# A change to a kernel

A Trainium2 kernel in Tile. Each change is traced through the code before it is run; then its result is given, and at the end why.

## The inputs

The reference program's inputs, by name, type and shape:

~~~text
r_batch_user: int32 [16384, 69]
r_batch_label: int32 [16384, 1]
L0_rec_emb: float32 [100001, 96]
L0_rec_W1: float32 [384, 64]
L0_rec_b1: float32 [64]
L0_rec_a1: float32 [64]
L0_rec_W2: float32 [64, 16]
L0_rec_b2: float32 [16]
L0_rec_W3: float32 [16, 1]
L0_rec_b3: float32 [1]
L0_rec_Wf1: float32 [1056, 200]
L0_rec_bf1: float32 [200]
L0_rec_af1: float32 [200]
L0_rec_Wf2: float32 [200, 80]
L0_rec_bf2: float32 [80]
L0_rec_af2: float32 [80]
L0_rec_Wf3: float32 [80, 1]
L0_rec_bf3: float32 [1]
L0_rec_window: float32 [10, 69]
~~~

## The kernel

This version passes the check below.

~~~python
from contextlib import ExitStack
import numpy as np
import concourse.bass as bass
import concourse.tile as tile
from concourse import mybir
from concourse._compat import with_exitstack
from concourse.masks import make_identity
F32 = mybir.dt.float32
TOK,DONE,TAIL,POOLED,ACC,CUR,PT={},set(),set(),set(),{},{},{}
I32 = mybir.dt.int32
U8 = mybir.dt.uint8
AF = mybir.ActivationFunctionType
ALU = mybir.AluOpType
PSUM = bass.MemoryType.PSUM
P = 128
B, F, E, G = 16384, 69, 96, 10
ITEM_NUM = 100000
H1, H2 = 64, 16
D1, D2 = 200, 80
DH = D1 // 2
BLK = 512
NBLK = B // BLK
FM = 64
NTAIL = F - FM
NS = BLK // FM
NMAIN = BLK // NS
NCH = NMAIN + NTAIL
NQ = BLK // P
NT = NCH * 4
NCOL = NT + NQ
NPAIR = NBLK * NCH // 2
S_DICE = float(1.0 / np.sqrt(1.0 + 1e-9))
S_BN = float(1.0 / np.sqrt(1.0 + 1e-5))
POOL_LAG = 10
NIDS = 4
EARLY = 20
CLOSE = 8
ROW_BYTES = 4 * E
SLOT = 3
SP_CHUNKS = [2 * (10 * s + 8) + 1 for s in range(109)]
SP_RING = 4
ACT_CHUNKS = [2 * (8 * s + 11) for s in range(136)]
ACT_RING = 3
ACT_ROWS = 16
ACT_STEPS = -(-P // ACT_ROWS)
SINGLES = SP_CHUNKS + ACT_CHUNKS
NSB = (len(SINGLES) + P - 1) // P
NSEM = 8
RING_BYTES = 4096
TAIL_AT = [48 + 5 * f for f in range(NTAIL)]
def chunk_of(c):
    n, k = divmod(c, NCH)
    if n == NBLK - 1:
        if k >= EARLY:
            k = NMAIN + k - EARLY if k < EARLY + NTAIL else k - NTAIL
    elif k in TAIL_AT:
        k = NMAIN + TAIL_AT.index(k)
    else:
        k -= sum(at < k for at in TAIL_AT)
    return n, k
class Pack:
    def __init__(self, **shapes):
        self.places, self.width = {}, 0
        for name, (row, n, m) in shapes.items():
            self.places[name] = slice(row, row + n), slice(self.width, self.width + m)
            self.width += m
    def of(self, tile, name):
        p, c = self.places[name]
        return tile[p, c]
    def fill(self, **values):
        t = np.zeros((P, self.width), np.float32)
        for name, v in values.items():
            p, c = self.places[name]
            t[p, c] = v
        return t
NEAR = Pack(
    W1=(0, E, 4 * H1),
    b1=(E, 1, H1),
    a1=(0, P, 1),
    W2T=(0, H2, 2 * H1),
    W3=(0, H2, 1),
    b2=(0, H2, 1),
    b3=(0, P, 1),
    wtile=(0, P, 2 * G),
)
FAR = Pack(
    wrow=(0, E, NTAIL * G),
    Wf1=(0, E, (G + 1) * D1),
    Wf2=(0, DH, 2 * D2),
    Wf3=(0, D2, 1),
    bf1=(0, DH, 2),
    af1=(0, DH, 2),
    bf2=(0, D2, 1),
    af2=(0, D2, 1),
    bf3=(0, P, 1),
)
@with_exitstack
def rec_kernel(
    ctx: ExitStack,
    tc: tile.TileContext,
    idx0: bass.AP,
    idx: bass.AP,
    emb: bass.AP,
    rows: bass.AP,
    single_rows: bass.AP,
    near: bass.AP,
    far: bass.AP,
    out: bass.AP,
    ring: bass.AP,
):
    nc = tc.nc
    row_bytes = rows.bitcast(U8).rearrange("(o n) k -> o (n k)", o=1)
    const = ctx.enter_context(tc.tile_pool(name="const", bufs=1))
    ipool = ctx.enter_context(tc.tile_pool(name="ipool", bufs=2))
    upool = ctx.enter_context(tc.tile_pool(name="upool", bufs=17))
    tpool = ctx.enter_context(tc.tile_pool(name="tpool", bufs=4))
    ypool = ctx.enter_context(tc.tile_pool(name="ypool", bufs=7))
    rpool = ctx.enter_context(tc.tile_pool(name="rpool", bufs=2))
    bpool = ctx.enter_context(tc.tile_pool(name="bpool", bufs=2))
    xpool = ctx.enter_context(tc.tile_pool(name="xpool", bufs=1))
    def by_field(ap):
        return ap.rearrange("e (s o) -> e s o", o=1).to_broadcast([ap.shape[0], NS, FM])
    ids = {0: const.tile([P, NCOL], I32, name="ids0")}
    nc.sync.dma_start(out=ids[0], in_=idx0)
    def load_ids(n):
        t = ipool.tile([P, NIDS, NCOL], I32, tag="ids", name=f"ids{n}")
        nc.sync.dma_start(out=t.rearrange("p b n -> p (b n)"), in_=idx[(n - 1) // NIDS])
        for k in range(NIDS):
            ids[n + k] = t[:, k, :]
    offsets = const.tile([P, NSB, P], I32, name="offsets")
    nc.sync.dma_start(out=offsets.rearrange("p b r -> p (b r)"), in_=single_rows)
    nc.vector.tensor_scalar(offsets, offsets, 3, None, ALU.mult)
    nc.vector.tensor_scalar(offsets, offsets, 7, None, ALU.logical_shift_left)
    wn = const.tile([P, NEAR.width], F32, name="wn")
    nc.sync.dma_start(out=wn, in_=near)
    wf = const.tile([P, FAR.width], F32, name="wf")
    nc.sync.dma_start(out=wf, in_=far)
    ident = const.tile([P, P], F32, name="ident")
    make_identity(nc, ident)
    w1 = NEAR.of(wn, "W1").rearrange("e (k h) -> e k h", h=H1)
    Cq = const.tile([E + 1, H1], F32, name="Cq")
    nc.vector.tensor_add(Cq[0:E, :], w1[:, 0, :], w1[:, 2, :])
    nc.vector.tensor_copy(Cq[E : E + 1], NEAR.of(wn, "b1"))
    Wp = w1[:, 3, :]
    As = [const.tile([P, NMAIN // 4, H1], F32, name=f"A{i}") for i in range(2)]
    nc.vector.tensor_sub(As[0][0:E, 0, :], w1[:, 1, :], w1[:, 2, :])
    nc.vector.tensor_copy(As[0][0:E, 1:, :], As[0][0:E, 0:1, :].to_broadcast([E, NMAIN // 4 - 1, H1]))
    nc.vector.tensor_copy(As[1][0:E], As[0][0:E])
    A = As[0][0:E, 0, :]
    uTs = [[const.tile([P, 512], F32, name=f"uT{v}_{i}") for i in range(3)] for v in range(4)]
    def ones():
        for i in range(3):
            for v in range(4):
                nc.vector.tensor_copy(
                    uTs[v][i][E:P, :].rearrange("e (s f) -> e s f", f=FM),
                    by_field(ident[E:P, E + v * NS : E + (v + 1) * NS]),
                )
    qTs = []
    for i in range(2):
        t = const.tile([E + 1, BLK], F32, name=f"qT{i}")
        nc.vector.memset(t[E : E + 1, :], 1.0)
        qTs.append(t)
    a1c = NEAR.of(wn, "a1")
    na1c = const.tile([P, 1], F32, name="na1c")
    nc.vector.tensor_scalar(na1c, a1c, -1.0, 1.0, ALU.mult, ALU.add)
    w3 = NEAR.of(wn, "W3")
    w3b = const.tile([H2, E], F32, name="w3b")
    nc.vector.tensor_copy(w3b, w3.to_broadcast([H2, E]))
    b2m = const.tile([H2, P], F32, name="b2m")
    nc.vector.tensor_copy(b2m, NEAR.of(wn, "b2").to_broadcast([H2, P]))
    v2 = const.tile([P, 32], F32, name="v2")
    nc.vector.memset(v2, 0.0)
    vrep = const.tile([P, E], F32, name="vrep")
    bb = const.tile([P, 1], F32, name="bb")
    R = NEAR.of(wn, "wtile")
    wr = FAR.of(wf, "wrow").rearrange("e (f g) -> e f g", g=G)
    wf1 = FAR.of(wf, "Wf1").rearrange("e (k n) -> e k n", n=D1)
    wf2 = FAR.of(wf, "Wf2").rearrange("e (k n) -> e k n", n=D2)
    wf3 = FAR.of(wf, "Wf3")
    bf1c = [FAR.of(wf, "bf1")[:, i : i + 1] for i in range(2)]
    af1c = [FAR.of(wf, "af1")[:, i : i + 1] for i in range(2)]
    bf2c = FAR.of(wf, "bf2")
    af2c = FAR.of(wf, "af2")
    bf3c = FAR.of(wf, "bf3")
    res = const.tile([P, NBLK * NQ], F32, name="res")
    def dice_weights(b, a, name):
        sb, sa, sna = (const.tile(list(b.shape), F32, name=f"{name}_{k}") for k in range(3))
        nc.vector.tensor_scalar_mul(sb, b, S_BN * S_DICE)
        nc.vector.tensor_scalar_mul(sa, a, S_BN)
        nc.vector.tensor_scalar(sna, a, -S_BN, S_BN, ALU.mult, ALU.add)
        return sb, sa, sna
    dice1 = [dice_weights(b, a, f"dice1_{i}") for i, (b, a) in enumerate(zip(bf1c, af1c))]
    dice2 = dice_weights(bf2c, af2c, "dice2")
    with tc.tile_pool(name="prep_ps", bufs=1, space=PSUM) as pps:
        pv = pps.tile([P, E], F32, name="pv")
        nc.tensor.matmul(pv, NEAR.of(wn, "W2T"), w3b, start=True, stop=True)
        nc.vector.tensor_copy(vrep, pv)
        for i in range(2):
            nc.vector.tensor_copy(v2[i * H1 : (i + 1) * H1, i : i + 1], pv[i * H1 : (i + 1) * H1, 0:1])
        pb = pps.tile([P, 1], F32, name="pb")
        nc.tensor.matmul(pb, b2m, w3, start=True, stop=True)
        nc.vector.tensor_add(bb, pb, NEAR.of(wn, "b3"))
    ps_tr = ctx.enter_context(tc.tile_pool(name="ps_tr", bufs=4, space=PSUM))
    ps_h = ctx.enter_context(tc.tile_pool(name="ps_h", bufs=2, space=PSUM))
    ps_x = ctx.enter_context(tc.tile_pool(name="ps_x", bufs=1, space=PSUM))
    ps_acc = ctx.enter_context(tc.tile_pool(name="ps_acc", bufs=1, space=PSUM))
    shared = ps_acc.tile([P, 512], F32, tag="shared", name="shared")
    sets = shared[0:E, 0:320].rearrange("e (k j s g) -> e k j s g", k=2, j=2, g=G)
    def place(b, n):
        start = 320 + 32 * (b // 4 % 5) + 8 * (b % 4)
        return shared[:, start : start + 8 * n].rearrange("p (t k j) -> p t k j", t=4, j=2)
    V = const.tile([E, NTAIL, D1], F32, name="V")
    def tail_weights(f):
        nc.vector.tensor_scalar_mul(V[:, f, :], wf1[:, 0, :], wr[:, f, 0:1])
        for g in range(1, G):
            nc.vector.scalar_tensor_tensor(
                V[:, f, :], wf1[:, g, :], wr[:, f, g : g + 1], V[:, f, :], ALU.mult, ALU.add
            )
    def gather(table, dst, index):
        nc.gpsimd.indirect_dma_start(
            out=dst,
            out_offset=None,
            in_=table,
            in_offset=bass.IndirectOffsetOnAxis(ap=index, axis=0),
        )
    places = {}
    class Singles:
        def __init__(self, name, engine, kind, chunks, first, buffers, group):
            self.name, self.engine, self.kind, self.group = name, engine, kind, group
            self.chunks, self.first, self.buffers = chunks, first, buffers
            self.sems = [tc.alloc_semaphore(f"{name}{k}") for k in range(NSEM)]
            self.given = [0] * NSEM
        def load(self, s, start):
            i, stop = self.first + s, min(P, start + self.group)
            _, values = nc.values_load_multi_w_load_instructions(
                offsets[i % P : i % P + 1, i // P, start:stop],
                engines=[self.kind],
                min_val=0,
                max_val=ITEM_NUM * ROW_BYTES,
                skip_runtime_bounds_check_because="offsets of rows of the table",
            )
            self.values = dict(enumerate(values, start))
        def fetch(self, s, start, stop):
            b, k = self.buffers[s % len(self.buffers)], s % NSEM
            for r in range(start, stop):
                if r % self.group == 0:
                    self.load(s, r)
                d = self.engine.dma_start(
                    out=ring[r : r + 1, b], in_=row_bytes[:, bass.ds(self.values[r], ROW_BYTES)]
                ).then_inc(self.sems[k], 16)
                tc.no_tile_sem_insts.add(d.ins.name)
                tc.declare_no_dep(d.ins, group=f"ring{b}", reason="a buffer's readers have waited for its rows")
                fresh.setdefault(b, []).append(d.ins)
            if stop == P:
                for ins in fresh.pop(b):
                    tc.add_to_no_dep_group(f"ring{b}", ins)
                self.given[k] += 16 * P
                places[self.chunks[s]] = b, self.sems[k], self.given[k]
    fresh = {}
    def single(c, t):
        return places.get(c) if t == SLOT else None
    def wait_for_single(c, t):
        if single(c, t):
            nc.tensor.wait_ge(*single(c, t)[1:])
    def read_rows(op, out, u, c, t, other, **how):
        at = single(c, t)
        ins = op(out, ring[:, at[0]].bitcast(F32) if at else u[:, 4 * (c % 2) + t, :], other, **how)
        if at:
            tc.declare_no_dep(ins.ins, group=f"ring{at[0]}", reason="waited for by semaphore")
    def head_gather(n):
        q = bpool.tile([P, NQ, E], F32, tag="q", name=f"q{n}")
        for k in range(NQ):
            gather(emb, q[:, k, :], ids[n][:, NT + k : NT + k + 1])
        return q
    def head_turn(n, q):
        TOK['q',n%2]=n
        pq = ps_x.tile([E, BLK], F32, tag="x", name=f"pq{n}")
        for k in range(NQ):
            nc.tensor.transpose(pq[:, k * P : (k + 1) * P], q[:, k, :], ident)
        nc.vector.tensor_copy(qTs[n % 2][0:E, 0:BLK], pq)
    def head_rows(n, halves=(0, 1)):
        TOK['A',n%2]=n
        for h in halves:
            pc = ps_x.tile([P, NMAIN // 8, H1], F32, tag="x", name=f"pc{n}_{h}")
            for k in range(NMAIN // 8):
                x = (h * NMAIN // 8 + k) * 4 * NS
                nc.tensor.matmul(pc[E:P, k, :], qTs[n % 2][:, x : x + 4 * NS], Cq, start=True, stop=True)
            nc.scalar.copy(As[n % 2][E:P, h * NMAIN // 8 : (h + 1) * NMAIN // 8, :], pc[E:P])
    turns = [0] * 4
    def room(k):
        v = k % 4 if k < NMAIN else turns.index(min(turns))
        turns[v] += 1
        return uTs[v][turns[v] % len(uTs[v])]
    def fetch(i, between=None):
        u = upool.tile([P, 8, E], F32, tag="u", name=f"u{i}")
        uT = []
        quT = tpool.tile([E, 2, 512], F32, tag="quT", name=f"quT{i}")
        for j in range(2):
            if j == 1 and between:
                between()
            n, k = chunk_of(2 * i + j)
            ptr = ps_tr.tile([E, 512], F32, tag="tr", name=f"ptr{i}_{j}")
            for t in range(4):
                if single(2 * i + j, t):
                    wait_for_single(2 * i + j, t)
                else:
                    gather(rows, u[:, 4 * j + t, :], ids[n][:, 4 * k + t : 4 * k + t + 1])
                read_rows(nc.tensor.transpose, ptr[:, t * P : (t + 1) * P], u, 2 * i + j, t, ident)
            uT.append(room(k)); TOK[id(uT[-1])]=(i,j)
            nc.vector.tensor_copy(uT[j][0:E], ptr)
            q = qTs[n % 2][0:E]
            if k < NMAIN:
                nc.vector.tensor_tensor(
                    quT[:, j, :].rearrange("e (s f) -> e s f", f=FM),
                    ptr.rearrange("e (s f) -> e s f", f=FM),
                    by_field(q[:, k * NS : (k + 1) * NS]),
                    ALU.mult,
                )
            else:
                nc.vector.tensor_tensor(quT[:, j, :], ptr, q[:, 0:BLK], ALU.mult)
        return u, uT, quT
    def hidden(i, uT, quT):
        ph = ps_h.tile([P, 512], F32, tag="h", name=f"ph{i}")
        places = [chunk_of(2 * i + j) for j in range(2)]
        sums = [ph[j * H1 : (j + 1) * H1, :] for j in range(2)]
        for j in range(2): assert TOK[id(uT[j])]==(i,j)
        for (n,k) in places: assert ('q',n%2) in TOK and TOK['q',n%2]==n, (n,TOK); assert k>=NMAIN or TOK['A',n%2]==n
        for (n, k), p in zip(places, sums):
            if k >= NMAIN:
                nc.tensor.matmul(p, Cq, qTs[n % 2], start=True, stop=False)
        for j, ((n, k), p) in enumerate(zip(places, sums)):
            if k < NMAIN:
                nc.tensor.matmul(p, As[n % 2][:, k // 4, :], uT[j], start=True, stop=False)
            else:
                nc.tensor.matmul(p, A, uT[j][0:E], start=False, stop=False)
        for j, p in enumerate(sums):
            nc.tensor.matmul(p, Wp, quT[:, j, :], start=False, stop=True)
        y = ypool.tile([P, 512], F32, tag="y", name=f"y{i}")
        nc.scalar.activation(y, ph, AF.Sigmoid, scale=S_DICE)
        gates[i] = ph
        ys[i] = y
    def product(i):
        ph, y = gates.pop(i), ys[i]; DONE.add(i)
        nc.vector.scalar_tensor_tensor(y, y, na1c, ph, ALU.mult, ALU.mult)
        nc.vector.scalar_tensor_tensor(y, ph, a1c, y, ALU.mult, ALU.add)
    def attend(i, b, n):
        out = place(b, n); assert i in DONE; PT[b//4%5,i%4]=i
        for t in range(4):
            nc.tensor.matmul(out[:, t, i - b, :], ys[i][:, t * P : (t + 1) * P], v2[:, 0:2], start=True, stop=True)
    def attend_tail(i, j, y, uT):
        n, k = chunk_of(2 * i + j)
        pa = ps_x.tile([E, 512], F32, tag="x", name=f"pa{i}_{j}")
        assert TOK[id(uT[j])]==(i,j); assert not DONE or i in DONE; TAIL.add((n,k)); CUR['pre']=n
        nc.tensor.matmul(pa, vrep[j * H1 : (j + 1) * H1, :], y[j * H1 : (j + 1) * H1, :], start=True, stop=True)
        nc.vector.scalar_tensor_tensor(pres[n][:, k - NMAIN, :], pa, bb[0:E], uT[j][0:E], ALU.add, ALU.mult)
    def weigh(b, n):
        pt = place(b, n); assert all(PT[b//4%5,k%4]==k for k in range(b,b+n))
        rw = rpool.tile([P, 16, 2, 2 * G], F32, tag="rw", name=f"rw{b}")[:, 0 : 4 * n]
        for j in range(2):
            nc.vector.scalar_tensor_tensor(
                rw[:, :, j, :],
                pt.rearrange("p t k j -> p (t k) j")[:, :, j : j + 1].to_broadcast([P, 4 * n, 2 * G]),
                bb,
                R.rearrange("p (o g) -> p o g", o=1).to_broadcast([P, 4 * n, 2 * G]),
                ALU.add,
                ALU.mult,
            )
        for k in range(n):
            rws[b + k] = rw[:, k::n]
            ys.pop(b + k)
    def pool_sums(i):
        u, rw = us.pop(i), rws.pop(i)
        todo = [(j, *chunk_of(2 * i + j)) for j in range(2)]
        todo = [(j, n, k) for j, n, k in todo if k < NMAIN]
        if not todo:
            return
        pa = sets[:, i % 2]
        for j, n, k in todo:
            for t in range(4):
                read_rows(
                    nc.tensor.matmul,
                    pa[:, j, 2 * t : 2 * t + 2, :].rearrange("e n g -> e (n g)"),
                    u,
                    2 * i + j,
                    t,
                    rw[:, t, j, :],
                    start=True,
                    stop=True,
                )
        accs[i] = pa, todo; ACC[i%2]=i
    def pool_copy(i):
        if i not in accs:
            return
        pa, todo = accs.pop(i); POOLED.update((n,k) for j,n,k in todo); assert ACC[i%2]==i
        if len(todo) == 2:
            _, n, k = todo[0]
            nc.vector.tensor_copy(
                pooled[n][:, :, k * NS : (k + 2) * NS].rearrange("e g s -> e s g"),
                pa.rearrange("e j s g -> e (j s) g"),
            )
        else:
            j, n, k = todo[0]
            nc.vector.tensor_copy(
                pooled[n][:, :, k * NS : (k + 1) * NS].rearrange("e g s -> e s g"), pa[:, j]
            )
    def dice(x, g, p, b, weights):
        sb, sa, sna = weights
        nc.scalar.activation(g, p, AF.Sigmoid, bias=sb, scale=S_BN * S_DICE)
        nc.scalar.activation(g, g, AF.Identity, bias=sa, scale=sna)
        nc.vector.scalar_tensor_tensor(x, p, b, g, ALU.add, ALU.mult)
    KTOP = G + 1 + NTAIL
    def top1(n, cols, h, part, p1):
        if part == 0:
            banks, tag = (ps_tr, "tr") if n == NBLK - 1 and h == 1 else (ps_x, "x")
            p1 = banks.tile([DH, BLK], F32, tag=tag, name=f"p1_{n}_{h}_{cols.start}")[:, cols]
        for k in range(part * KTOP // 4, (part + 1) * KTOP // 4):
            if k < NTAIL: assert (n,NMAIN+k) in TAIL and CUR['pre']==n,(n,k)
            if k>NTAIL: assert all((n,m) in POOLED for m in range(cols.start//NS,cols.stop//NS)),(n,k,cols,[m for m in range(64) if (n,m) not in POOLED])
            if k==NTAIL: assert TOK['q',n%2]==n
            if k < NTAIL:
                w, x = V[:, k], pres[n][:, k, cols]
            elif k == NTAIL:
                w, x = wf1[:, G], qTs[n % 2][0:E, cols]
            else:
                w, x = wf1[:, k - NTAIL - 1], pooled[n][:, k - NTAIL - 1, cols]
            nc.tensor.matmul(p1, w[:, h * DH : (h + 1) * DH], x, start=(k == 0), stop=(k == KTOP - 1))
        if part < 3:
            return p1
        g1 = xpool.tile([DH, BLK], F32, tag="g1", name=f"g1_{n}_{h}_{cols.start}")[:, cols]
        dice(x1s[n][:, h, cols], g1, p1, bf1c[h], dice1[h])
    def top2(n, cols):
        x2 = xpool.tile([D2, BLK], F32, tag="x2", name=f"x2_{n}_{cols.start}")[:, cols]
        g2 = xpool.tile([DH, BLK], F32, tag="g1", name=f"g2_{n}_{cols.start}")[0:D2, cols]
        p2 = ps_x.tile([D2, BLK], F32, tag="x", name=f"p2_{n}_{cols.start}")[:, cols]
        for i in range(2):
            nc.tensor.matmul(p2, wf2[:, i, :], x1s[n][:, i, cols], start=(i == 0), stop=(i == 1))
        dice(x2, g2, p2, bf2c, dice2)
        return x2
    def top3(n, cols, x2):
        k0, k1 = cols.start // P, cols.stop // P
        p3 = shared[:, 480 + NQ * (n % 2) + k0 : 480 + NQ * (n % 2) + k1]
        for k in range(k1 - k0):
            nc.tensor.matmul(p3[:, k : k + 1], x2[:, k * P : (k + 1) * P], wf3, start=True, stop=True)
        nc.vector.tensor_scalar(res[:, n * NQ + k0 : n * NQ + k1], p3, bf3c, None, ALU.add)
    def store(n):
        p4 = ps_tr.tile([n, P], F32, tag="tr", name="p4")
        nc.tensor.transpose(p4, res[:, 0:n], ident)
        r = ypool.tile([P, 512], F32, tag="y", name="r")[0:n, 0:P]
        nc.vector.tensor_copy(r, p4)
        nc.sync.dma_start(out=out[0 : n * P].rearrange("(m p) o -> m (p o)", p=P), in_=r)
    def top3_last(x2):
        p3 = ps_x.tile([1, P], F32, tag="x", name="p3_last")
        nc.tensor.matmul(p3, wf3, x2, start=True, stop=True)
        r = ypool.tile([P, 512], F32, tag="y", name="r1")[0:1, 0:P]
        nc.vector.tensor_scalar(r, p3, bf3c[0:1], None, ALU.add)
        nc.sync.dma_start(out=out[B - P :].rearrange("p o -> o p"), in_=r)
    pooled, pres, x1s, x2s, qs, us, hs, ys, rws, p1s, gates, accs = ({} for _ in range(12))
    def top_steps(n, cols):
        def half(h, part):
            if n not in x1s:
                x1s[n] = xpool.tile([DH, 2, BLK], F32, tag="x1", name=f"x1_{n}")
            p1s[n] = top1(n, cols, h, part, p1s.get(n))
        steps = [lambda h=h, part=part: half(h, part) for h in range(2) for part in range(4)]
        steps.append(lambda: x2s.__setitem__(n, top2(n, cols)))
        if n * BLK + cols.stop < B:
            steps.append(lambda: top3(n, cols, x2s.pop(n)))
        else:
            steps.append(lambda: top3_last(x2s.pop(n)))
        return steps
    def rows_of(b, n):
        def work():
            for k in range(n):
                attend(b + k, b, n)
        return work
    def spread_of(b, n):
        return lambda: weigh(b, n)
    def pool_of(k):
        def work():
            pool_sums(k)
            pool_copy(k)
        return work
    def hidden_of(k):
        def work():
            hidden(k, *hs[k])
            product(k)
        return work
    def sums_of(k):
        return lambda: hidden(k, *hs[k])
    def product_of(k):
        return lambda: product(k)
    def tails_of(k):
        def work():
            uT = hs.pop(k)[0]
            for j in range(2):
                if chunk_of(2 * k + j)[1] >= NMAIN:
                    attend_tail(k, j, ys[k], uT)
        return work
    def fetch_of(k, between=()):
        def work():
            for j in range(2):
                n = chunk_of(2 * k + j)[0]
                if n not in pooled:
                    pooled[n] = bpool.tile([E, G, BLK], F32, tag="pooled", name=f"pooled{n}")
                    pres[n] = xpool.tile([E, NTAIL, BLK], F32, tag="pre", name=f"pre{n}")
            u, uT, quT = fetch(k, lambda: [w() for w in between])
            us[k], hs[k] = u, (uT, quT)
        return work
    plan = {}
    def at(step, *work):
        plan.setdefault(step, []).extend(work)
    by_sync = Singles("sp", nc.sync, mybir.EngineType.SP, SP_CHUNKS, 0, range(SP_RING), 32)
    for s, m in enumerate(SP_CHUNKS):
        at(max(0, m // 2 - 6), lambda s=s: by_sync.fetch(s, 0, P))
    by_scalar = Singles(
        "act",
        nc.scalar,
        mybir.EngineType.Activation,
        ACT_CHUNKS,
        len(SP_CHUNKS),
        range(SP_RING, SP_RING + ACT_RING),
        2 * ACT_ROWS,
    )
    turn = {}
    for s, m in enumerate(ACT_CHUNKS):
        for k in range(ACT_STEPS):
            turn.setdefault(m // 2 - 2 - ACT_STEPS + k, []).append((s, k * ACT_ROWS, min(P, (k + 1) * ACT_ROWS)))
    def scalar_rows(i):
        for s, start, stop in turn.get(i, []):
            by_scalar.fetch(s, start, stop)
    c = NPAIR - CLOSE
    e = c - CLOSE
    for i in range(e):
        if i >= 4:
            at(i, tails_of(i - 4))
        if i >= 2:
            at(i, sums_of(i - 2))
        at(i, lambda i=i: scalar_rows(i))
        for k in [i - 5] if i < e - 1 else [i - 5, i - 4]:
            if k >= 0:
                at(i, lambda k=k: attend(k, k - k % 4, 4))
        if i >= 3:
            at(i, product_of(i - 3))
        if i < e - 2:
            if i >= POOL_LAG:
                at(i, lambda k=i - POOL_LAG: pool_sums(k))
            if i > POOL_LAG:
                at(i, lambda k=i - POOL_LAG - 1: pool_copy(k))
        else:
            for k in {2: (-13, -12), 1: (-11, -10)}[e - i]:
                at(i, lambda k=k: pool_copy(e + k), lambda k=k: pool_sums(e + k + 1))
        at(i, fetch_of(i))
        if i >= 9 and (i - 9) % 4 == 0:
            at(i, lambda b=i - 9: weigh(b, 4))
        elif i == e - 1:
            at(i, lambda: weigh(e - 8, 4))
    at(e, product_of(e - 3), lambda: pool_copy(e - 9), tails_of(e - 4))
    for i in range(e, c):
        if (i - 3) % 4 == 3:
            at(i, rows_of(i - 6, 4))
        at(i, tails_of(i - 3))
        if (i - 4) % 4 == 3:
            at(i, spread_of(i - 7, 4))
        at(i, hidden_of(i - 2), lambda i=i: scalar_rows(i))
        for k in {0: (-16, -15), 1: (-14,), 2: (-13,), 3: (-12, -11), 4: (-10, -9), 7: (-8, -7)}.get(i - e, ()):
            at(i, pool_of(c + k))
        at(i, fetch_of(i))
    at(c, pool_of(c - 6), pool_of(c - 5), tails_of(c - 3), hidden_of(c - 2), fetch_of(c))
    at(c + 1, tails_of(c - 2), hidden_of(c - 1), fetch_of(c + 1))
    at(c + 2, rows_of(c - 4, 4), tails_of(c - 1), hidden_of(c), spread_of(c - 4, 4), pool_of(c - 4), fetch_of(c + 2))
    at(c + 3, pool_of(c - 3), pool_of(c - 2), hidden_of(c + 1), fetch_of(c + 3, [hidden_of(c + 2)]))
    at(c + 4, pool_of(c - 1), fetch_of(c + 4, [hidden_of(c + 3)]))
    at(c + 5, rows_of(c, 4), spread_of(c, 4), pool_of(c), fetch_of(c + 5, [hidden_of(c + 4)]))
    at(c + 6, pool_of(c + 1), pool_of(c + 2), fetch_of(c + 6, [hidden_of(c + 5)]))
    at(c + 7, pool_of(c + 3), rows_of(c + 4, 2), fetch_of(c + 7, [spread_of(c + 4, 2), hidden_of(c + 6)]))
    for n in range(NBLK):
        first, end = n * NCH // 2, ((n + 1) * NCH - 1) // 2
        if n > 0:
            if n % NIDS == 1:
                at(max(0, first - 50), lambda n=n: load_ids(n))
            at(first - 16, lambda n=n: qs.__setitem__(n, head_gather(n)))
            at(first - 13, lambda n=n: head_turn(n, qs.pop(n)))
            at(first - 11, lambda n=n: head_rows(n, [0]))
            at(first - 9, lambda n=n: head_rows(n, [1]))
        steps = [12, 12, 13, 13, 15, 15, 16, 16, 18, 20] if n < NBLK - 2 else [12, 12, 12, 12, 13, 13, 13, 13, 18, 19]
        if n < NBLK - 1:
            for step, work in zip(steps, top_steps(n, slice(0, BLK))):
                at(end + step, work)
    for f in range(NTAIL):
        at(2 + 2 * f, lambda f=f: tail_weights(f))
    quarter = [top_steps(NBLK - 1, slice(r * P, (r + 1) * P)) for r in range(NQ)]
    for s, step in enumerate([1, 1, 1, 2, 2, 2, 2, 3, 3, 3]):
        at(c - 8 + step, quarter[0][s])
    for s, step in enumerate([5, 5, 5, 5, 6, 6, 6, 6, 7, 9]):
        at(c - 8 + step, quarter[1][s])
    d = NPAIR
    at(d, pool_of(c + 4), hidden_of(c + 7), pool_of(c + 5), *quarter[2][0:4], rows_of(c + 6, 2), quarter[2][4])
    at(d, spread_of(c + 6, 2), *quarter[2][5:8], pool_of(c + 6), quarter[2][8], pool_of(c + 7))
    at(d, quarter[2][9], quarter[3][0], lambda: store(B // P - 1), *quarter[3][1:])
    with tc.manual_schedule():
        qs[0] = head_gather(0)
        head_turn(0, qs.pop(0))
        head_rows(0)
        ones()
        for i in range(NPAIR + 1):
            for work in plan.pop(i, []):
                work()
    assert not plan
    assert len(POOLED)==NBLK*NMAIN and len(TAIL)==NBLK*NTAIL,(len(POOLED),len(TAIL))
    print('VERIFIED')
def kernel(**inputs):
    import concourse.bacc as bacc
    from concourse.bass_utils import run_bass_kernel_spmd
    x = {k.removeprefix("L0_rec_").removeprefix("r_"): np.asarray(v) for k, v in inputs.items()}
    user = x["batch_user"].reshape(NBLK, BLK, F)
    main = user[:, :, :FM].reshape(NBLK, NMAIN * 4, P).transpose(0, 2, 1)
    tail = user[:, :, FM:].reshape(NBLK, NQ, P, NTAIL).transpose(0, 2, 3, 1).reshape(NBLK, P, NTAIL * NQ)
    labels = x["batch_label"].reshape(NBLK, NQ, P).transpose(0, 2, 1)
    window = x["window"]
    wtile = np.zeros((2, FM, 2, G), np.float32)
    for n in range(2):
        wtile[n, :, n, :] = window[:, :FM].T
    ids = np.concatenate([main, tail, labels], axis=2)
    groups = np.concatenate([ids[1:], ids[:1]], axis=0).reshape(-1, NIDS, P, NCOL)
    def side_by_side(a, n):
        return a.reshape(n, -1, a.shape[1]).transpose(1, 0, 2).reshape(-1, n * a.shape[1])
    singles = np.zeros((P, NSB, P), np.int32)
    for s, m in enumerate(SINGLES):
        n, k = chunk_of(m)
        singles[s % P, s // P] = ids[n][:, 4 * k + SLOT]
    arrays = {
        "idx0": ids[0],
        "idx": groups.transpose(0, 2, 1, 3).reshape(-1, P, NIDS * NCOL),
        "emb": x["emb"],
        "rows": np.concatenate([x["emb"][:ITEM_NUM], np.zeros((1, E), np.float32)], axis=0),
        "single_rows": singles.reshape(P, -1),
        "near": NEAR.fill(
            W1=side_by_side(x["W1"], 4),
            b1=x["b1"],
            a1=np.tile(x["a1"], 2)[:, None],
            W2T=np.tile(x["W2"].T, 2),
            W3=x["W3"],
            b2=x["b2"][:, None],
            b3=x["b3"],
            wtile=wtile.reshape(P, 2 * G),
        ),
        "far": FAR.fill(
            wrow=window[:, FM:].T.reshape(-1),
            Wf1=side_by_side(x["Wf1"], G + 1),
            Wf2=side_by_side(x["Wf2"], 2),
            Wf3=x["Wf3"],
            bf1=x["bf1"].reshape(2, DH).T,
            af1=x["af1"].reshape(2, DH).T,
            bf2=x["bf2"][:, None],
            af2=x["af2"][:, None],
            bf3=x["bf3"],
        ),
    }
    arrays = {f"in_{k}": np.ascontiguousarray(v) for k, v in arrays.items()}
    nc = bacc.Bacc("TRN2", target_bir_lowering=False, num_devices=1, dynamic_dma_scratch_size=RING_BYTES)
    args = [
        nc.dram_tensor(k, v.shape, mybir.dt.from_np(v.dtype), kind="ExternalInput").ap() for k, v in arrays.items()
    ]
    out = nc.dram_tensor("out_0", (B, 1), F32, kind="ExternalOutput").ap()
    ring = nc.alloc_sbuf_tensor("ring", [P, SP_RING + ACT_RING, ROW_BYTES], U8).ap()
    with tile.TileContext(nc) as tc:
        rec_kernel(tc, *args, out, ring)
    r = run_bass_kernel_spmd(nc, [arrays], core_ids=[0])
    return r.results[0]["out_0"]
~~~

## The check

Each version is built for the chip and then run in the instruction-level simulator with its race detector on. The run must end, and the outputs must be finite and agree with the reference within bounds. A version can fail by a data race, a semaphore race, a deadlock, NaN or inf, wrong values, a read of memory that it has not written, or a refusal by the build. The simulator fills memory that was never written with NaN and refuses most reads of bytes that still belong to an earlier tile. Tile gives a tile its slot at its first write; tiles of one tag take their slots in the order in which the code first writes them, while other ready work may be reordered; a deadlock over slots is found when the kernel is built.

## Change 1, to the kernel above

~~~diff
--- before.py
+++ after.py
@@ -35,13 +35,18 @@
 NIDS = 4
 EARLY = 20
 CLOSE = 8
+QUARTERS = [
+    [-12, -12, -11, -11, -10, -10, -9, -9, -8, -7],
+    [-5, -5, -5, -4, -3, -3, -3, -2, -1, 0],
+    [3, 3, 3, 4, 5, 5, 5, 6, 7],
+]
 ROW_BYTES = 4 * E
 SLOT = 3
-SP_CHUNKS = [2 * (10 * s + 8) + 1 for s in range(109)]
+SP_CHUNKS = [2 * (8 * s + 8) + 1 for s in range(136)]
 SP_RING = 4
-ACT_CHUNKS = [2 * (8 * s + 11) for s in range(136)]
+ACT_CHUNKS = [2 * (11 * s + 14) for s in range(98)]
 ACT_RING = 3
-ACT_ROWS = 16
+ACT_ROWS = 12
 ACT_STEPS = -(-P // ACT_ROWS)
 SINGLES = SP_CHUNKS + ACT_CHUNKS
 NSB = (len(SINGLES) + P - 1) // P
@@ -459,7 +464,7 @@
         def half(h, part):
             if n not in x1s:
                 x1s[n] = xpool.tile([DH, 2, BLK], F32, tag="x1", name=f"x1_{n}")
-            p1s[n] = top1(n, cols, h, part, p1s.get(n))
+            p1s[n, h] = top1(n, cols, h, part, p1s.get((n, h)))
         steps = [lambda h=h, part=part: half(h, part) for h in range(2) for part in range(4)]
         steps.append(lambda: x2s.__setitem__(n, top2(n, cols)))
         if n * BLK + cols.stop < B:
@@ -518,7 +523,7 @@
         ACT_CHUNKS,
         len(SP_CHUNKS),
         range(SP_RING, SP_RING + ACT_RING),
-        2 * ACT_ROWS,
+        3 * ACT_ROWS,
     )
     turn = {}
     for s, m in enumerate(ACT_CHUNKS):
@@ -528,50 +533,58 @@
         for s, start, stop in turn.get(i, []):
             by_scalar.fetch(s, start, stop)
     c = NPAIR - CLOSE
-    e = c - CLOSE
-    for i in range(e):
+    f = c - 40
+    pooled_to = 0
+    for i in range(c - 12):
         if i >= 4:
             at(i, tails_of(i - 4))
         if i >= 2:
             at(i, sums_of(i - 2))
         at(i, lambda i=i: scalar_rows(i))
-        for k in [i - 5] if i < e - 1 else [i - 5, i - 4]:
+        for k in [i - 5] if i < f else [i - 5, i - 4] if i == f else [i - 4]:
             if k >= 0:
-                at(i, lambda k=k: attend(k, k - k % 4, 4))
+                at(i, lambda k=k: attend(k, k - k % 4, 4) if k < f - 8 else attend(k, k - k % 2, 2))
         if i >= 3:
             at(i, product_of(i - 3))
-        if i < e - 2:
-            if i >= POOL_LAG:
-                at(i, lambda k=i - POOL_LAG: pool_sums(k))
-            if i > POOL_LAG:
-                at(i, lambda k=i - POOL_LAG - 1: pool_copy(k))
-        else:
-            for k in {2: (-13, -12), 1: (-11, -10)}[e - i]:
-                at(i, lambda k=k: pool_copy(e + k), lambda k=k: pool_sums(e + k + 1))
+        pools = range(pooled_to, max(pooled_to, i - (POOL_LAG if i < f else max(7, POOL_LAG - 1 - (i - f) // 6)) + 1))
+        at(i, *[lambda k=k: pool_copy(k) for k in copies] if i else [])
+        at(i, *[lambda k=k: pool_sums(k) for k in pools])
+        copies = pools
+        pooled_to = max(pooled_to, pools.stop)
         at(i, fetch_of(i))
-        if i >= 9 and (i - 9) % 4 == 0:
+        if i < f and i >= 9 and (i - 9) % 4 == 0:
             at(i, lambda b=i - 9: weigh(b, 4))
-        elif i == e - 1:
-            at(i, lambda: weigh(e - 8, 4))
-    at(e, product_of(e - 3), lambda: pool_copy(e - 9), tails_of(e - 4))
-    for i in range(e, c):
-        if (i - 3) % 4 == 3:
-            at(i, rows_of(i - 6, 4))
-        at(i, tails_of(i - 3))
-        if (i - 4) % 4 == 3:
-            at(i, spread_of(i - 7, 4))
-        at(i, hidden_of(i - 2), lambda i=i: scalar_rows(i))
-        for k in {0: (-16, -15), 1: (-14,), 2: (-13,), 3: (-12, -11), 4: (-10, -9), 7: (-8, -7)}.get(i - e, ()):
-            at(i, pool_of(c + k))
+        elif i >= f and i % 2 == 0:
+            at(i, *[lambda b=b: weigh(b, 2) for b in ([i - 8, i - 6] if i == f else [i - 6])])
+    quarter = [top_steps(NBLK - 1, slice(r * P, (r + 1) * P)) for r in range(NQ)]
+    for i in range(c - 12, NPAIR):
+        band = i - 3 if (i - c) % 2 and i > c - 11 else None
+        if i == c - 12:
+            at(i, *[lambda k=k: pool_copy(k) for k in copies], product_of(c - 15), pool_of(c - 19), tails_of(c - 16), tails_of(c - 15), hidden_of(c - 14), spread_of(c - 18, 2))
+        elif i == c - 11:
+            at(i, pool_of(c - 18), tails_of(c - 14), rows_of(c - 16, 4))
+        elif i == c - 10:
+            at(i, pool_of(c - 17), pool_of(c - 16), pool_of(c - 15))
+        elif i == c - 9:
+            at(i, pool_of(c - 14))
+        elif i == c - 8:
+            at(i, pool_of(c - 13), pool_of(c - 12))
+        elif i == c - 7:
+            at(i, pool_of(c - 11))
+        elif band is None:
+            at(i, pool_of(i - 4), pool_of(i - 3))
+        if band is not None:
+            at(i, rows_of(band, 2))
+        if i > c - 12:
+            at(i, tails_of(i - 2))
+        at(i, hidden_of(i - 1), lambda i=i: scalar_rows(i))
+        if i == c - 11:
+            at(i, spread_of(c - 16, 4))
+        if band is not None:
+            at(i, spread_of(band, 2))
+        for r, steps in enumerate(QUARTERS):
+            at(i, *[work for step, work in zip(steps, quarter[r]) if c + step == i])
         at(i, fetch_of(i))
-    at(c, pool_of(c - 6), pool_of(c - 5), tails_of(c - 3), hidden_of(c - 2), fetch_of(c))
-    at(c + 1, tails_of(c - 2), hidden_of(c - 1), fetch_of(c + 1))
-    at(c + 2, rows_of(c - 4, 4), tails_of(c - 1), hidden_of(c), spread_of(c - 4, 4), pool_of(c - 4), fetch_of(c + 2))
-    at(c + 3, pool_of(c - 3), pool_of(c - 2), hidden_of(c + 1), fetch_of(c + 3, [hidden_of(c + 2)]))
-    at(c + 4, pool_of(c - 1), fetch_of(c + 4, [hidden_of(c + 3)]))
-    at(c + 5, rows_of(c, 4), spread_of(c, 4), pool_of(c), fetch_of(c + 5, [hidden_of(c + 4)]))
-    at(c + 6, pool_of(c + 1), pool_of(c + 2), fetch_of(c + 6, [hidden_of(c + 5)]))
-    at(c + 7, pool_of(c + 3), rows_of(c + 4, 2), fetch_of(c + 7, [spread_of(c + 4, 2), hidden_of(c + 6)]))
     for n in range(NBLK):
         first, end = n * NCH // 2, ((n + 1) * NCH - 1) // 2
         if n > 0:
@@ -587,15 +600,10 @@
                 at(end + step, work)
     for f in range(NTAIL):
         at(2 + 2 * f, lambda f=f: tail_weights(f))
-    quarter = [top_steps(NBLK - 1, slice(r * P, (r + 1) * P)) for r in range(NQ)]
-    for s, step in enumerate([1, 1, 1, 2, 2, 2, 2, 3, 3, 3]):
-        at(c - 8 + step, quarter[0][s])
-    for s, step in enumerate([5, 5, 5, 5, 6, 6, 6, 6, 7, 9]):
-        at(c - 8 + step, quarter[1][s])
-    d = NPAIR
-    at(d, pool_of(c + 4), hidden_of(c + 7), pool_of(c + 5), *quarter[2][0:4], rows_of(c + 6, 2), quarter[2][4])
-    at(d, spread_of(c + 6, 2), *quarter[2][5:8], pool_of(c + 6), quarter[2][8], pool_of(c + 7))
-    at(d, quarter[2][9], quarter[3][0], lambda: store(B // P - 1), *quarter[3][1:])
+    d, last = NPAIR, quarter[3]
+    at(d, pool_of(c + 4), hidden_of(c + 7), pool_of(c + 5), quarter[2][9], last[0], rows_of(c + 6, 2))
+    at(d, last[4], lambda: store(B // P - 1), spread_of(c + 6, 2), pool_of(c + 6), pool_of(c + 7))
+    at(d, *last[1:4], *last[5:])
     with tc.manual_schedule():
         qs[0] = head_gather(0)
         head_turn(0, qs.pop(0))
~~~

### Trace

1. Hunks in order.
 - `QUARTERS` is new: step offsets for the last block's `top_steps`. They touch tags "x", "x1", "g1", "x2" and "tr".
 - `SP_CHUNKS`/`ACT_CHUNKS`/`ACT_ROWS` change: the ring buffers, the `sp*` and `act*` semaphores, `offsets`.
 - `p1s[n, h]` replaces `p1s[n]`.
 - The ACT group becomes `3 * ACT_ROWS`.
 - The main loop now runs to `c - 12`, with a new name `f = c - 40`. Attend, weigh and pool timing change (`shared`, `rws`, `us`).
 - A closing loop `range(c - 12, NPAIR)` replaces the hand-written steps.
 - The old quarter placement goes, and step `d` is reordered.

2. Sizes. NPAIR = 32·69/2 = 1104, c = 1096, f = 1056, c - 12 = 1084. SP has 136 singles and ACT 98, 234 in all, so `NSB` stays 2. SP uses odd chunks and ACT even ones, so no chunk is fetched twice.

3. ACT fetch. `ACT_STEPS` = 11. For m//2 = 11s+14 the turns are 11s+1 to 11s+11, so two singles never interleave. Pieces start at 0, 12, 24, 36, …, 120, and `r % self.group == 0` with group 36 loads at 0, 36, 72 and 108, each a piece start. The last piece stops at 128. Every `self.values[r]` is loaded before use. Whether 36 live values fit the ACT registers (32 before) cannot be told from the printed lines; the Trainium skill does not say.

4. Ring reuse. SP single s is issued at step 8s+2 into buffer s%4. The previous occupant s-4 belongs to pair 8s-24, pooled by about step 8s-14. ACT single s starts at 11s+1; s-3 belongs to pair 11s-19, pooled at 11s-9. Reads are therefore emitted before refills. Semaphore k of 8 gets 16·128 per use, and `places` records the running total, so the target stays with its own increments: the same semaphore is next used eight singles later, after these rows are read. This closes.

5. `f` as a captured name. The line is `lambda k=k: attend(k, k - k % 4, 4) if k < f - 8 else attend(k, k - k % 2, 2)`. Only `k` is bound. `f` is read when `work()` runs, after `for f in range(NTAIL): at(2 + 2 * f, ...)` has left f = 4. Is `k < -4` ever true? No, so every main-loop attend uses the two-pair layout.
 For pair 0, attend writes offsets t·4+j from column 320; pair 2 writes 336 + t·4 + j. `weigh(0, 4)` reads offsets t·8+k·2+j. All 32 columns are written, but (t=1, k=0) is read at offset 8, where pair 0's t=2 lies. The `PT` assertion keys on `b//4%5` and `i%4`, so it passes. Scores reach the wrong samples: finite wrong values, if the program runs at all.

6. Pool bookkeeping in the main loop. `copies` is read while the plan is made, so the lambdas bind k. At i = 1083, `max(7, 9 - 27//6)` = 7 pools up to 1076. At 1084, `pool_of(c - 19)` is 1077, then 1078 at 1085 and 1079 to 1081 at 1086. No pair is skipped. Weights: `weigh(1076, 2)` at 1082, `spread_of(1078, 2)` at 1084, `spread_of(1080, 4)` at 1085. Each precedes its pool.

7. Closing loop. `hidden_of(i - 1)` at 1084 makes 1083, so `rows_of(1080, 4)` at 1085 finds all four in `DONE`. Bands at c-9, c-7, …, c+7 attend i-3 and i-2, hidden by then. The pools one step later follow the spread. This closes.

8. First quarter's inputs. Block 31 starts at chunk 2139. Its tails are chunks 2159 to 2163, pairs 1079 to 1081. `tails_of` for those runs at 1083 and, for 1080 and 1081, early in 1084, before quarter 0's part 0. Columns 0 to 127 need main chunks 0 to 15, pairs 1069 to 1077, pooled by 1084. The `top1` assertions hold.

9. Slots around quarter 0. `xpool` has `bufs=1`, so `x1_30` and `x1_31` share one slot. For n = 30, `end` = (31·69-1)//2 = 1069, and the unchanged list `[12, 12, 12, 12, 13, 13, 13, 13, 18, 19]` puts the halves at 1081 and 1082, `top2` at 1087 and `top3` at 1088.
 `QUARTERS[0]` puts h=0 parts 0 and 1 at 1084, parts 2 and 3 at 1085. Part 3 ends in `dice(x1s[n][:, h, cols], ...)`, whose `scalar_tensor_tensor` is the first write of `x1_31`. Does anything still need `x1_30` then? Yes: `nc.tensor.matmul(p2, wf2[:, i, :], x1s[n][:, i, cols], ...)` of `top2(30)`, emitted two steps later, at 1087. In the old plan quarter 0 began at c - 8 + 1 = 1089, after that read.

10. Can the read of `x1_30` move ahead? It writes `p2_30`, tag "x" in `ps_x`, `bufs=1`. The quarter's `p1_31_0` has the same tag (only h == 1 of the last block goes to `ps_tr`) and is first written at 1084, earlier. So `p2_30` waits for `p1_31_0` to be released. Its last reader is the `scalar_tensor_tensor` in `dice`, which writes `x1_31` and waits for `x1_30`'s release. That release waits for the matmul into `p2_30`.
 The cycle is: x1 slot → top2(30) → x slot → dice of quarter 0 → x1 slot. Neither tag has a second buffer, and tiles of one tag are first written in code order, so no reordering breaks it.

11. Remaining places. Keying `p1s` by (n, h) is needed for `last[0]` and `last[4]` open together; h=1 lies in "tr", so those two do not contend for "x". Step d pools every pair before `last[1:4]`, so its assertions hold. `QUARTERS[2]` has nine entries and `quarter[2][9]` runs at d, so none is lost.

12. Weighing. Two faults stand: the captured `f`, which scrambles scores, and the slot cycle over "x1" and "x". The cycle is certain on any schedule and is found at the build, before any value is computed, so the wrong values are never reached. The forecast is a deadlock reported by the build, with register pressure of step 3 as a small alternative.

Verdict before the run: it deadlocks (chance of passing: 2 in 100).

### Result

The version deadlocked.

~~~text
DeadlockException: Deadlock detected!
Tile x1_31_161606 (needed by I-161704, InstTensorScalarPtr from kernel.py::415) is waiting for a slot of tag 'x1' of pool 'xpool' (bufs=1); all of that tag's slots are held by x1_30_160996.
Tile u1099_162706 (needed by I-162711, InstDMACopy from kernel.py::225) is waiting for a slot of tag 'u' of pool 'upool' (bufs=17); all of that tag's slots are held by u1082_161430, u1083_161521, u1084_161616, u1085_161705, u1086_161768, u1087_161849, u1088_161932, u1089_162006, u1090_162073, u1091_162146, u1092_162221, u1093_162294, u1094_162369, u1095_162437, u1096_162506, u1097_162566, u1098_162633.
If the tiles on a line above must be live at the same time, raise bufs= for their tag or give some of them another tag.
  line 673, in kernel: with tile.TileContext(nc) as tc:
~~~

## Trying a fix

Steps 9 and 10 found it: `x1_31`, needed at line 415, waits for `x1_30`, held by `top2(30)` at 1087; `u1099` behind `u1082` likely only follows. `top2(30)` belongs before step 1084 opens `p1_31_0`. Step 5's rebound `f` is mended too.

~~~diff
--- before.py
+++ after.py
@@ -595,10 +595,10 @@
             at(first - 11, lambda n=n: head_rows(n, [0]))
             at(first - 9, lambda n=n: head_rows(n, [1]))
-        steps = [12, 12, 13, 13, 15, 15, 16, 16, 18, 20] if n < NBLK - 2 else [12, 12, 12, 12, 13, 13, 13, 13, 18, 19]
+        steps = [12, 12, 13, 13, 15, 15, 16, 16, 18, 20] if n < NBLK - 2 else [12, 12, 12, 12, 13, 13, 13, 13, 14, 15]
         if n < NBLK - 1:
             for step, work in zip(steps, top_steps(n, slice(0, BLK))):
                 at(end + step, work)
-    for f in range(NTAIL):
-        at(2 + 2 * f, lambda f=f: tail_weights(f))
+    for k in range(NTAIL):
+        at(2 + 2 * k, lambda k=k: tail_weights(k))
     d, last = NPAIR, quarter[3]
     at(d, pool_of(c + 4), hidden_of(c + 7), pool_of(c + 5), quarter[2][9], last[0], rows_of(c + 6, 2))
~~~

`top2(30)` moves to 1083 and `top3(30)` to 1084, so "x" is free before quarter 0, `x1_30` before `dice` at 1085 and `x2_30` before 1088. Both halves of block 30 end by 1082. With `f` kept at 1056, `attend` and `weigh` agree on the layout at every pair. The "rw", "y", "tr" and "u" counts fit. The 36 register values per ACT group remain the main risk, with the ring's new timing a smaller one. Chance of passing: 83 in 100.

The patched version was refused by the build.

~~~text
DOES NOT COMPILE: (TensorLoad: I-306)Source Kernel "kernel:"File "kernel.py",line 240 [INTERNAL_ERROR] [NCC_IXCG032] TensorLoad/Store needs more than 32 register slots
 6# 0x000055F7E251959B in bin/walrus_driver
[cut]
~~~

### A second try, on top of the first

The run shows the slot deadlock gone: the build now goes on to code generation, and a fault the deadlock hid shows. The message puts `TensorLoad` I-306 at line 240, in `load` of `Singles`, and says it needs more than 32 register slots; the trace below it is cut. `load` takes `offsets[..., start:stop]` with `stop = min(P, start + self.group)`. The SP group is 32, while change 1 made the ACT group `3 * ACT_ROWS` = 36, so its loads at rows 0, 36 and 72 take 36 values each. This is the doubt left open in step 3. The group must stay within 32. `2 * ACT_ROWS` = 24 does so, keeps `ACT_ROWS` at 12, and puts every load at a piece start: 0, 24, 48, 72, 96 and 120, the last with 8 values.

~~~diff
--- before.py
+++ after.py
@@ -524,5 +524,5 @@
         len(SP_CHUNKS),
         range(SP_RING, SP_RING + ACT_RING),
-        3 * ACT_ROWS,
+        2 * ACT_ROWS,
     )
     turn = {}
~~~

Each ACT load now takes 24 or 8 values, under the 32 slots named, and the SP loads of 32 are as in the passing kernel. Every row from 0 to 127 still finds its value, since a load covers two pieces of 12. ACT issues six loads per single in place of four. What remains is unproven at run time: the ring refills under the new chunk spacing, the semaphore counts and the score layouts, all of which recount cleanly. Chance of passing: 86 in 100.

The patched version passed the check.

The run confirms that the patched version meets the check; it was not run on a chip. The patch cures the deadlock, the oversized load and the late-read `f`. It gives up the 36-row ACT group and room for `top2(30)` to run later. Starting `QUARTERS[0]` after 1088 would also mend the order. One detail is off: "a load covers two pieces of 12", but the load at 120 covers one piece of 8.

## Why change 1 failed

The deciding rule, from the stated behaviour of Tile, is that a slot is taken at first write and must be released by its earlier tenant. The first kernel was protected by its quarter starting at c - 8 + 1 = 1089, after `top2(30)`.

The second rule comes from the build: one load into registers has a bounded number of slots, 32 by the message; loads of 32 values pass and the version with loads of 36 was refused. The first kernel stayed at that bound with `2 * ACT_ROWS` at 16 rows. Tile's ordering pass does not count these slots, so the deadlock hid this fault.

The late-read `f` falls under a rule of Python: a lambda reads a name that it has not bound when it is called. Before the change these lambdas bound all that they read from the plan's loops.

On a chip. The build stops while the instructions are being ordered, so no program exists and nothing reaches a chip.

The trace in hindsight. Steps 9 and 10 decided the deadlock; their 1069, 1085 and 1087 recount correctly. The "x" link is inferred, not printed by the message.

One false detail, in step 7: "The pools one step later follow the spread". The band at c - 9 spreads c - 12 and c - 11, and c - 11 is pooled at c - 7, two steps later; the order still holds.

Step 3's doubt about 36 values was a real fault, met as soon as the deadlock was gone, so step 12's "Two faults stand" was one short. Step 5's layout mismatch recounts correctly; the patched version passed with `f` already mended.

To carry over. When work on the last block is moved earlier in a manual schedule, check for each tag that the last reader of the tile whose slot the new tile takes is emitted before the new first write; with `bufs=1` that is the tile just before. A later reader that also needs a slot which the new work holds until after its own blocked first write closes a cycle that no reordering breaks. When a group of values loaded into registers grows, check its size against the bound of one load.
